# A change to a kernel

A Trainium2 kernel in raw Bass. Each change is traced through the code before it is run; then its result is given, and at the end why.

## The inputs

From the reference program:

~~~python
kernel_name = 'mk_prb_d1_jaxref_r4_b799e8'
~~~

The reference program's inputs, by name, type and shape:

~~~text
L0_attn_x: float32 [16, 1024, 256]
L0_attn_Wq: float32 [256, 256]
L0_attn_bq: float32 [256]
L0_attn_Wk: float32 [256, 256]
L0_attn_bk: float32 [256]
L0_attn_Wv: float32 [256, 256]
L0_attn_bv: float32 [256]
L0_attn_Wo: float32 [256, 256]
L0_attn_bo: float32 [256]
L0_attn_token_positions: int32 [512]
L0_ffn_W_fc: float32 [1024, 256]
L0_ffn_W_proj: float32 [256, 1024]
~~~

## The kernel

This version passes the check below. Parts that the changes do not touch are left out, as marked.

~~~python
from contextlib import ExitStack
import numpy as np
import concourse.bass as bass
from concourse import mybir
F32, F32R, BF16, I32 = mybir.dt.float32, mybir.dt.float32r, mybir.dt.bfloat16, mybir.dt.int32
ALU, ACT, AX = mybir.AluOpType, mybir.ActivationFunctionType, mybir.AxisListType
P = 128
B, S, D = 16, 1024, 256
H, DK, F = 16, 16, 1024
NF = DK // 2
THETA, LN_EPS, SCALE = 10000.0, 1e-5, 1.0 / DK ** 0.5
BETA, THRESHOLD, STEPS = 0.9, 1.0, 5
NT = S // P
G = 512
NG = S // G
KD = D // P
NFT = F // P
NTILE = H // 2
NQUAD = H // 4
VW = DK + 1
BOUND_HALF = 131 / 256
GAP_LIMIT = 64.0 / SCALE
MASKED = -1e30
UNITS = [(0, 0), (3, 0), (2, 0), (1, 0), (0, 1), (7, 1), (6, 1), (5, 1), (4, 1), (1, 1), (2, 1), (3, 1)]
assert sorted(UNITS) == [(kt, g) for kt in range(NT) for g in range(NG) if (g + 1) * G > kt * P]
NU = len(UNITS)
NUNIT = NQUAD * NU
GROUP_END = [n for n in range(NU) if n + 1 == NU or UNITS[n + 1][1] != UNITS[n][1]]
DIAG = [kt // (G // P) == g for kt, g in UNITS]
ND = sum(DIAG)
LAG = 2
NPB = 3
NSLOT = 2
def first_query(kt, g):
    return max(kt * P, g * G)
def width(n):
    kt, g = UNITS[n % NU]
    return (g + 1) * G - first_query(kt, g)
def diag_before(n):
    return n // NU * ND + sum(DIAG[:n % NU])
NFC = NG * NFT
FRONT = 4
MLP_END = NUNIT - 4
def mlp_halves():
    items = [item for i in range(FRONT, NFC) for item in ((0, i), (1, i - 1))] + [(1, NFC - 1)]
    halves = [(c, i, half) for c, i in items for half in range(2)]
    share = [width(n) + G // 2 if n < MLP_END else 0 for n in range(NUNIT + LAG)]
    total, done, steps, taken = sum(share), 0, [], 0
    for n in range(NUNIT + LAG):
        done += share[n]
        upto = len(halves) * done // total
        steps.append(halves[taken:upto])
        taken = upto
    return steps
def spike_thresholds():
    f = np.float32
    def count(y):
        mem, spikes = f(0), 0
        for _ in range(STEPS):
            reset = f(mem - f(THRESHOLD) > 0)
            mem = f(f(f(BETA) * mem + y) - reset * f(THRESHOLD))
            spikes += bool(mem - f(THRESHOLD) > 0)
        return spikes
# ... lines 64 to 72 left out
def layer_kernel(nc, x, wqk, bqk, wv, bv, wfc, wproj, wo, bo, tables, consts, selectors, out):
    edges = spike_thresholds()
    with ExitStack() as ctx:
        KB = 1024
        def here():
            return (nc.sbuf_base + 31) // 32 * 32
        arena_at = here()
        ctx.enter_context(nc.sbuf_tensor("arena", [P, 32 * KB // 4], F32))
        def shared(name, shape, dt, at):
            return nc.alloc_sbuf_tensor_at(name, shape, dt, offset=arena_at + at)
        def sb(name, shape, dt=F32):
            return ctx.enter_context(nc.sbuf_tensor(name, shape, dt))
# ... lines 85 to 137 left out
        recip_dram = nc.dram_tensor("recip_dram", [KD, H // KD, S], F32, kind="Internal").ap()
        pair = [ctx.enter_context(nc.psum_tensor(f"pair{i}", [P, 2, G], F32)) for i in range(4)]
# ... lines 140 to 142 left out
        QK_PAIR = (1, 3, 0, 1)
        v_bank = (pair[3][:, 0, :], pair[2][:, 1, :], pair[2][:, 0, :], pair[3][:, 1, :])
        def sem(name):
            return ctx.enter_context(nc.semaphore(name))
# ... lines 147 to 158 left out
        v_ps, v_copied, v_done = sem("v_ps"), sem("v_copied"), sem("v_done")
        wo_ps, out_done = sem("wo_ps"), sem("out_done")
        out_sent = [sem("out_sent0"), sem("out_sent1")]
        own_done = [sem("own_done0"), sem("own_done1")]
# ... lines 163 to 175 left out
        NMAX = H * NT
        STACK_DMAS = 3 * 2
        HALVES = mlp_halves()
        STEPS_ALL = range(NUNIT + LAG)
        CONTRACTED = {i: n for n in STEPS_ALL for c, i, half in HALVES[n] if c and half}
        XT_AT = {NUNIT - 1: 0, NUNIT: 1}
        Y_AT = {CONTRACTED[g * NFT + NFT - 1]: g for g in range(NG)}
        SPIKES_AT = {CONTRACTED[g * NFT + NFT - 1] + 2 * a + part: (g, a, range(3 * part, 3 * part + 3))
                     for g in range(NG) for a in range(2) for part in range(2)}
        assert max(SPIKES_AT) < NUNIT + LAG
        GROUP_ENDS = {q * NU + n + LAG: (q, g) for q in range(NQUAD) for g, n in enumerate(GROUP_END)}
        STATS_AT, ROOT_AT, XN_AT, BO_AT = 4, 21, 24, 6
        INVERT_AT, DIVIDE_AT = 2 * NU + LAG + 3, 2 * NU + LAG + 9
        stood = sem("stood")
        def alone(eng, s, value):
            eng.wait_ge(s, value)
            eng.sem_inc(stood, 1)
        block = ctx.enter_context(nc.Block())
        @block.sync
        def _(sp):
# ... lines 196 to 206 left out
            def load_x(b, last):
                alone(sp, norm_ps, last + 1)
                sp.dma_start(xn[:, :, :], x[b].rearrange("(t p) d -> p t d", p=P)).then_inc(x_in, 16)
            def load_resid(b):
                sp.dma_start(resid[:, :, :], x[b].rearrange("(t p) d -> p t d", p=P)).then_inc(resid_in, 16)
# ... lines 212 to 224 left out
            def store(b, banks):
                for n in banks:
                    alone(sp, out_done, b * 4 + n + 1)
                    sp.dma_start(out[b].rearrange("(t p) d -> p t d", p=P)[:, 2 * n:2 * n + 2, :],
                                 out_sb[n % 2][:, :, :]).then_inc(out_sent[n % 2], 16)
            def stored(b):
                for s in out_sent:
                    alone(sp, s, (b + 1) * 2 * 16)
            def load_shift(b):
                for n in range(2):
                    if n == 0:
                        sp.wait_ge(norm_used, b + 1)
                    else:
                        alone(sp, shift_in, (b * 2 + 1) * NG * 16)
                        sp.wait_ge(shift_done, b + 1)
                    for g in range(NG):
                        sp.dma_start(q_stack[6:P:64, :, g * G:(g + 1) * G].bitcast(F32),
                                     shift[g * H:(g + 1) * H, :].bitcast(F32)).then_inc(shift_in, 16)
# ... lines 243 to 276 left out
        def _(pool):
            def chained(ins):
                ins.then_inc(ln_step, 1)
# ... lines 280 to 283 left out
            LN_OPS = 5
# ... lines 285 to 298 left out
            def add_bo(b, t):
                if t == 0:
                    pool.wait_ge(resid_in, b * 16 + 16)
                pool.tensor_tensor(resid[:, t, :], resid[:, t, :], bo_sb[:, :], ALU.add).then_inc(xb_done, 1)
            def add_bv(b, tiles):
                for t in tiles:
                    if t % 2 == 0:
                        pool.wait_ge(v_copied, b * 4 + t // 2 + 1)
                    heads = v_sb[:, t, :, 0:DK]
                    pool.tensor_tensor(heads, heads, bv_sb[:, :].rearrange("p (h d) -> p h d", d=DK), ALU.add
                                       ).then_inc(v_done, 1)
            def rotary(b, last):
                for u in range(4):
                    pool.wait_ge(rot_done, b * 4 + u + 1)
                    pool.tensor_tensor(rot[u % 2][:, :, :], rot[u % 2][:, :, :], rot_b[u % 2][:, :, :], ALU.add
                                       ).then_inc(rot_sum, 1)
                    if u == 1:
                        if last is not None:
                            pool.wait_ge(numer_in[1], (last + 1) * 2 * 4 * 16)
                            pool.wait_ge(denom_in, (last + 1) * NQUAD * 16)
                        pool.wait_ge(plane_hi, b * 4 + 2)
                        q, k = (planes[i][:, 0, :, :].bitcast(F32) for i in range(2))
                        pool.tensor_tensor(own_qk[:, 0, :, :], q, k, ALU.mult).then_inc(own_done[0], 1)
            def widest_gap(b):
                alone(pool, gap_done, b + 1)
                pool.partition_all_reduce(gap_all[:, :], gap[:, :], NG * H, bass.bass_isa.ReduceOp.max
                                          ).then_inc(gap_max, 1)
            def h_low(b, i):
                if i >= 2:
                    pool.wait_ge(proj_done, b * NFC + i - 1)
                pool.wait_ge(h_hi_done, b * NFC + i + 1)
                pool.tensor_tensor(h_lo[i % 2][:, :], h_sq[:, :], h_hi[i % 2][:, :].bitcast(F32),
                                   ALU.subtract).then_inc(h_lo_done, 1)
            def mask(b, n):
                alone(pool, exp_done, (b * NUNIT + n) * 2 + 2)
                view = probs[n % NPB][:, :, 0:P]
                pool.affine_select(view, view, [[0, 4], [1, P]], ALU.is_ge, 0.0, base=0,
                                   channel_multiplier=-1).then_inc(mask_done, 1)
            def projection(b, last):
                rotary(b, last)
                add_bv(b, range(4))
                h_low(b, 0)
                h_low(b, 1)
                widest_gap(b)
                for i in range(2, FRONT):
                    h_low(b, i)
            def attention(b, more):
                for n in STEPS_ALL:
                    if n < NUNIT and DIAG[n % NU]:
                        mask(b, n)
                    for c, i, half in HALVES[n]:
                        if not c and half:
                            h_low(b, i)
                    if n < NT // 2:
                        add_bv(b, [NT // 2 + n])
                    if BO_AT <= n < BO_AT + NT:
                        add_bo(b, n - BO_AT)
                    if n == ROOT_AT and more:
                        root(b + 1)
            root(0)
            pool.wait_ge(bias_in, 16 * 2)
            projection(0, None)
            with pool.Fori(0, B - 1) as b:
                attention(b, True)
                projection(b + 1, b)
            attention(B - 1, False)
        @block.scalar
        def _(act):
            def high_xT(b, n):
                g, k = n // 2, n % 2
                act.wait_ge(xT_ps, b * 4 + n + 1)
                act.activation(xT_hi[:, k, g * G:(g + 1) * G], xT_bank[n], ACT.Copy).then_inc(xT_hi_done, 1)
            def high_qk(b, u):
                act.wait_ge(rot_sum, b * 4 + u + 1)
                if u >= 2:
                    act.wait_ge(stacked[u % 2], (b * 2 + 1) * STACK_DMAS * 16)
                    act.wait_ge(own_done[0], b + 1)
                act.activation(planes[u % 2][:, 0, :, :], rot[u % 2][:, :, :], ACT.Copy).then_inc(plane_hi, 1)
                act.activation(squares[:, u, :, :], rot[u % 2][:, :, :], ACT.Square).then_inc(sq_done, 1)
            def take_v(b, n):
                act.wait_ge(v_ps, b * 4 + n + 1)
                act.activation(v_sb[:, 2 * n:2 * n + 2, :, 0:DK], v_bank[n].rearrange(
                    "p (t h d) -> p t h d", t=2, d=DK), ACT.Copy).then_inc(v_copied, 1)
            def rectify(b, i):
                if i >= 1:
                    act.wait_ge(h_lo_done, b * NFC + i)
                act.wait_ge(fc_ps, b * NFC + i + 1)
                act.activation(h_sq[:, :], fc_bank, ACT.Relu).then_inc(relu_done, 1)
            def projection(b):
                high_xT(b, 2)
                high_xT(b, 3)
                high_qk(b, 0)
                high_qk(b, 1)
                for n in range(4):
                    take_v(b, n)
                high_qk(b, 2)
                rectify(b, 0)
                high_qk(b, 3)
                for i in range(1, FRONT):
                    rectify(b, i)
            def attention(b, more):
                for n in STEPS_ALL:
                    if n < NUNIT:
                        w = width(n)
                        if n >= NPB:
                            act.wait_ge(pv_done, b * NUNIT + n - NPB + 1)
                        for pr in range(2):
                            m = 2 * n + pr
                            act.wait_ge(scores_ps, b * 2 * NUNIT + m + 1)
                            act.activation(probs[n % NPB][:, 2 * pr:2 * pr + 2, 0:w], pair[m % NSLOT][:, :, 0:w],
                                           ACT.Exp, scale=SCALE).then_inc(exp_done, 1)
                    for c, i, half in HALVES[n]:
                        if not c and half:
                            rectify(b, i)
                    if more and n in XT_AT:
                        high_xT(b + 1, XT_AT[n])
            for n, (hi, whole) in enumerate(((wqk_hi, wqk_in), (wv_hi, wv_in), (wfc_hi, wfc_in), (wproj_hi, wproj_in))):
                act.wait_ge(w_in[n], 16)
                act.activation(hi[:, :, :], whole[:, :, :], ACT.Copy).then_inc(w_hi, 1)
                if n == 1:
                    for k in range(2):
                        high_xT(0, k)
            projection(0)
            with act.Fori(0, B - 1) as b:
                attention(b, True)
                projection(b + 1)
            attention(B - 1, False)
        @block.vector
        def _(dve):
            dve.memset(k_stack[:, :, :].bitcast(F32), 1.0).then_inc(cleared, 1)
            weights = ((wqk_hi, wqk_lo, wqk_in), (wv_hi, wv_lo, wv_in), (wfc_hi, wfc_lo, wfc_in),
                       (wproj_hi, wproj_lo, wproj_in))
            def low_weight(n):
                hi, lo, whole = weights[n]
                dve.wait_ge(w_hi, n + 1)
                dve.tensor_tensor(lo[:, :, :], whole[:, :, :], hi[:, :, :].bitcast(F32), ALU.subtract).then_inc(w_lo, 1)
            def small_constants():
                dve.wait_ge(consts_in, 16 * 3)
                dve.tensor_copy(sel[:, :], sel_in[:, :]
                                ).then_inc(consts_done, 1)
                dve.tensor_scalar(neg_bqk[:, :], bqk_sb[:, :], -1.0, None, ALU.mult).then_inc(consts_done, 1)
            def statistics(b, t):
                if t == 0:
                    dve.wait_ge(x_in, b * 16 + 16)
                dve.bn_stats(stats[:, t, :], xn[:, t, :]).then_inc(stats_done, 1)
            def variance(b):
                base = b * 6
                dve.wait_ge(stats_done, b * NT + NT)
                dve.tensor_tensor(mean_gap[:, :], stats[:, :, 1], stats[:, :, 4], ALU.subtract).then_inc(vec_step, 1)
                dve.tensor_tensor(mean[:, :], stats[:, :, 1], stats[:, :, 4], ALU.add).then_inc(vec_step, 1)
                dve.tensor_tensor(var[:, :], stats[:, :, 2], stats[:, :, 5], ALU.add).then_inc(vec_step, 1)
                dve.wait_ge(vec_step, base + 3)
                dve.tensor_tensor(mean_gap[:, :], mean_gap[:, :], mean_gap[:, :], ALU.mult).then_inc(vec_step, 1)
                dve.tensor_scalar(mean[:, :], mean[:, :], 0.5, None, ALU.mult).then_inc(vec_step, 1)
                dve.tensor_scalar(var[:, :], var[:, :], 1.0 / D, LN_EPS, ALU.mult, ALU.add).then_inc(vec_step, 1)
                dve.wait_ge(vec_step, base + 6)
                dve.scalar_tensor_tensor(var[:, :], mean_gap[:, :], 0.25, var[:, :], ALU.mult, ALU.add
                                         ).then_inc(var_done, 1)
            def normalise(b, t):
                dve.wait_ge(rstd_done, b + 1)
                dve.tensor_scalar(xn[:, t, :], xn[:, t, :], mean[:, t:t + 1], rstd[:, t:t + 1],
                                  ALU.subtract, ALU.mult).then_inc(xn_done, 1)
            def low_xT(b, n):
                g, k = n // 2, n % 2
                cols = slice(g * G, (g + 1) * G)
                dve.wait_ge(xT_hi_done, b * 4 + n + 1)
                dve.tensor_tensor(xT_lo[:, k, cols], xT_bank[n], xT_hi[:, k, cols].bitcast(F32),
                                  ALU.subtract).then_inc(xT_lo_done, 1)
            def rotate(b, u):
                g, is_k = u // 2, u % 2
                cos, sin = (table[:, n, g * G:(g + 1) * G] for n in range(2))
                even, odd = (pair[QK_PAIR[u]][:, eo, :] for eo in range(2))
                e_bias, o_bias = (bqk_sb[:, 2 * is_k + eo:2 * is_k + eo + 1] for eo in range(2))
                neg_o_bias = neg_bqk[:, 2 * is_k + 1:2 * is_k + 2]
                dve.wait_ge(qk_ps, b * 4 + u + 1)
                if u >= 2:
                    dve.wait_ge(rot_sum, b * 4 + u - 1)
                    dve.wait_ge(sq_done, b * 4 + u - 1)
                    dve.wait_ge(plane_lo, b * 4 + u - 1)
                part = rot[u % 2]
                dve.scalar_tensor_tensor(part[:, 0, :], even, e_bias, cos, ALU.add, ALU.mult)
                dve.scalar_tensor_tensor(part[:, 1, :], even, e_bias, sin, ALU.add, ALU.mult)
                dve.scalar_tensor_tensor(rot_b[u % 2][:, 0, :], odd, neg_o_bias, sin, ALU.subtract, ALU.mult, reverse0=True)
                dve.scalar_tensor_tensor(rot_b[u % 2][:, 1, :], odd, o_bias, cos, ALU.add, ALU.mult).then_inc(rot_done, 1)
            def own_product(b):
                dve.wait_ge(plane_hi, b * 4 + 4)
                q, k = (planes[i][:, 0, :, :].bitcast(F32) for i in range(2))
                dve.tensor_tensor(own_qk[:, 1, :, :], q, k, ALU.mult).then_inc(own_done[1], 1)
            def low_qk(b, u):
                dve.wait_ge(plane_hi, b * 4 + u + 1)
                dve.tensor_tensor(planes[u % 2][:, 1, :, :], rot[u % 2][:, :, :],
                                  planes[u % 2][:, 0, :, :].bitcast(F32), ALU.subtract).then_inc(plane_lo, 1)
            def invert(b, k):
                dve.wait_ge(denom_in, (b * NQUAD + 2 * k + 2) * 16)
                dve.reciprocal(denom[:, :], denom[:, :]).then_inc(recip_done, 1)
            def divide(b, k):
                dve.wait_ge(numer_in[k], (b + 1) * 2 * 4 * 16)
                dve.wait_ge(recip_in, (b * KD + k + 1) * 16)
                dve.tensor_tensor(attn[:, k, :], attn[:, k, :], recip_rows[:, :], ALU.mult).then_inc(attn_done, 1)
            def finish(b, banks):
                for n in banks:
                    if n >= 2:
                        dve.wait_ge(out_sent[n % 2], (b * 2 + 1) * 16)
                    dve.wait_ge(wo_ps, b * 4 + n + 1)
                    dve.tensor_tensor(out_sb[n % 2][:, :, :], pair[n // 2][:, n % 2, :].rearrange(
                        "p (t d) -> p t d", d=D), resid[:, 2 * n:2 * n + 2, :], ALU.add).then_inc(out_done, 1)
            def bound(b):
                dve.wait_ge(norm_ps, b + 1)
                dve.tensor_reduce(bound_max[:, :], norm_bank, AX.X, ALU.max).then_inc(bound_step, 1)
                dve.wait_ge(bound_step, b * 5 + 1)
                for part, to in ((1, q_gap), (2, k_max), (3, k_max1)):
                    dve.tensor_copy(to[:, :], bound_max[32 * part:32 * part + 32, :]).then_inc(bound_step, 1)
                dve.wait_ge(bound_step, b * 5 + 4)
                dve.tensor_tensor(k_max[:, :], k_max[:, :], k_max1[:, :], ALU.max).then_inc(bound_step, 1)
                dve.wait_ge(bound_step, b * 5 + 5)
                dve.scalar_tensor_tensor(gap[:, :], k_max[:, :], BOUND_HALF, q_gap[:, :], ALU.mult, ALU.add
                                         ).then_inc(gap_done, 1)
                dve.tensor_scalar(shift[:, :], norm_bank[0:32, :], k_max[:, 0:1], -BOUND_HALF, ALU.add, ALU.mult
                                  ).then_inc(norm_used, 1)
            def raise_flag(b):
                dve.wait_ge(gap_max, b + 1)
                dve.tensor_scalar(flag[:, :], gap_all[0:1, :], GAP_LIMIT, None, ALU.is_gt).then_inc(flag_done, 1)
            def exact_shift(b):
                flat = pair[0][:, :, :].rearrange("p a q -> p (a q)")
                dve.memset(row_max[:, :, :], 0.0).then_inc(max_step, 1)
                for m in range(NMAX):
                    h, qt = m // NT, m % NT
                    col = qt // (NT // NG) * H + (h % 2) * NTILE + h // 2
                    dve.wait_ge(max_ps, b * (NMAX + 1) + m + 1)
                    dve.tensor_tensor(flat[:, qt * P:(qt + 1) * P], flat[:, qt * P:(qt + 1) * P], causal, ALU.add
                                      ).then_inc(max_step, 1)
                    dve.wait_ge(max_step, b * (NMAX + 1) + m + 2)
                    dve.tensor_reduce(row_max[:, qt, col:col + 1], flat[:, 0:(qt + 1) * P], AX.X, ALU.max
                                      ).then_inc(max_done, 1)
                dve.wait_ge(max_ps, b * (NMAX + 1) + NMAX + 1)
                dve.tensor_tensor(shift[:, :], shift[:, :].bitcast(F32), pair[0][0:NG * H, 0, :], ALU.subtract
                                  ).then_inc(shift_done, 1)
            def settle_shift(b):
                alone(dve, flag_done, b + 1)
                loose = dve.value_load(flag[0:1, 0:1], min_val=0, max_val=1)
                with dve.If(loose > 0):
                    exact_shift(b)
                with dve.Else():
                    dve.sem_inc(max_done, NMAX)
                    dve.sem_inc(max_step, NMAX + 1)
                    dve.sem_inc(shift_done, 1)
            def activate_h(b, i):
                dve.wait_ge(relu_done, b * NFC + i + 1)
                dve.tensor_tensor(h_sq[:, :], h_sq[:, :], h_sq[:, :], ALU.mult).then_inc(sq_h, 1)
                if i >= 2:
                    dve.wait_ge(proj_done, b * NFC + i - 1)
                dve.wait_ge(sq_h, b * NFC + i + 1)
                dve.tensor_copy(h_hi[i % 2][:, :], h_sq[:, :]).then_inc(h_hi_done, 1)
            def spikes(b, g, a, stages):
                base = ((b * NG + g) * 2 + a) * STEPS
                y = y_sb[:, a, :]
                for s in stages:
                    if s == 0:
                        dve.wait_ge(y_copied, b * 4 + g * 2 + a + 1)
                        if g or a:
                            dve.wait_ge(resid_done, b * 4 + g * 2 + a)
                        dve.tensor_scalar(count[:, :], y, edges[s], None, ALU.is_gt).then_inc(spike_step, 1)
                    elif s < STEPS:
                        dve.wait_ge(spike_step, base + s)
                        dve.scalar_tensor_tensor(count[:, :], y, edges[s], count[:, :], ALU.is_gt, ALU.add
                                                 ).then_inc(spike_step, 1)
                    else:
                        dve.wait_ge(xb_done, b * NT + NT)
                        dve.wait_ge(spike_step, base + STEPS)
                        tiles = slice(4 * g + 2 * a, 4 * g + 2 * a + 2)
                        dve.scalar_tensor_tensor(
                            resid[:, tiles, :], count[:, :].rearrange("p (t d) -> p t d", d=D), 1.0 / STEPS,
                            resid[:, tiles, :], ALU.mult, ALU.add).then_inc(resid_done, 1)
            def take_y(b, g):
                dve.wait_ge(proj_done, b * NFC + (g + 1) * NFT)
                if g == 0:
                    dve.wait_ge(xb_done, b * NT + NT)
                else:
                    dve.wait_ge(attn_done, b * KD + 1)
                for a in range(2):
                    dve.tensor_copy(y_sb[:, a, :], proj_bank[:, a, :]).then_inc(y_copied, 1)
            def take_numer(b, quad, g):
                dve.wait_ge(pv_done, b * NUNIT + quad * NU + GROUP_END[g] + 1)
                if g == 0 and quad >= 1:
                    dve.wait_ge(numer_in[(quad - 1) // 2], (b * 2 + (quad - 1) % 2 + 1) * 4 * 16)
                    dve.wait_ge(denom_in, (b * NQUAD + quad) * 16)
                dve.tensor_copy(numer[:, g * G:(g + 1) * G], pv_bank).then_inc(numer_done, 1)
            def projection(b, last):
                low_xT(b, 2)
                rotate(b, 0)
                low_xT(b, 3)
                if last is not None:
                    invert(last, 1)
                rotate(b, 1)
                low_qk(b, 0)
                rotate(b, 2)
                low_qk(b, 1)
                if last is not None:
                    divide(last, 1)
                else:
                    low_weight(2)
                rotate(b, 3)
                low_qk(b, 2)
                if last is None:
                    low_weight(3)
                activate_h(b, 0)
                own_product(b)
                low_qk(b, 3)
                if last is not None:
                    finish(last, range(2))
                activate_h(b, 1)
                bound(b)
                raise_flag(b)
                settle_shift(b)
                if last is not None:
                    finish(last, range(2, 4))
                for i in range(2, FRONT):
                    activate_h(b, i)
            def attention(b, more):
                for n in STEPS_ALL:
                    if n in GROUP_ENDS:
                        take_numer(b, *GROUP_ENDS[n])
                    if n in Y_AT:
                        take_y(b, Y_AT[n])
                    if n in SPIKES_AT:
                        spikes(b, *SPIKES_AT[n])
                    if n == INVERT_AT:
                        invert(b, 0)
                    if n == DIVIDE_AT:
                        divide(b, 0)
                    if more:
                        if STATS_AT <= n < STATS_AT + NT:
                            statistics(b + 1, n - STATS_AT)
                        if n == STATS_AT + NT:
                            variance(b + 1)
                        if XN_AT <= n < XN_AT + NT:
                            normalise(b + 1, n - XN_AT)
                        if n in XT_AT:
                            low_xT(b + 1, XT_AT[n])
                    for c, i, half in HALVES[n]:
                        if not c and half:
                            activate_h(b, i)
            for t in range(NT):
                statistics(0, t)
            variance(0)
            small_constants()
            low_weight(0)
            low_weight(1)
            for t in range(NT):
                normalise(0, t)
            for n in range(2):
                low_xT(0, n)
            dve.wait_ge(table_in, 16)
            dve.wait_ge(consts_done, 2)
            projection(0, None)
            with dve.Fori(0, B - 1) as b:
                attention(b, True)
                projection(b + 1, b)
            attention(B - 1, False)
            invert(B - 1, 1)
            divide(B - 1, 1)
            finish(B - 1, range(4))
        @block.tensor
        def _(pe):
            def split_product(bank, parts):
                for n, (lhsT, rhs) in enumerate(parts):
                    ins = pe.matmul(bank, lhsT, rhs, start=n == 0, stop=n == len(parts) - 1)
                return ins
            def transpose(b, n, last):
                g, k = n // 2, n % 2
                pe.wait_ge(xn_done, b * NT + 4 * g + 4)
                if n == 3:
                    pe.wait_ge(xT_lo_done, b * 4 + 1)
                if n == 0 and last is not None:
                    pe.wait_ge(relu_done, last * NFC + NFC)
                if n == 1 and last is not None:
                    pe.wait_ge(exp_done, (last + 1) * NUNIT * 2 - 1)
                for t in range(4):
                    ins = pe.transpose(xT_bank[n][:, t * P:(t + 1) * P], xn[:, 4 * g + t, k * P:(k + 1) * P], ident)
                ins.then_inc(xT_ps, 1)
            def queries_keys(b, last):
                for u in range(4):
                    g, is_k = u // 2, u % 2
                    cols = slice(g * G, (g + 1) * G)
                    pe.wait_ge(xT_lo_done, b * 4 + (2 if u < 2 else 4))
                    if u == 0 and last is not None:
                        pe.wait_ge(exp_done, (last + 1) * NUNIT * 2)
                    if u == 0:
                        transpose(b, 2, last)
                    if u == 1:
                        transpose(b, 3, last)
                        if last is not None:
                            pe.wait_ge(y_copied, last * 4 + 4)
                    if u == 3:
                        pe.wait_ge(rot_done, b * 4 + 1)
                    for eo in range(2):
                        m = slice((2 * is_k + eo) * P, (2 * is_k + eo + 1) * P)
                        parts = [p for k in range(KD) for p in (
                            (wqk_hi[:, k, m], xT_hi[:, k, cols]), (wqk_lo[:, k, m], xT_hi[:, k, cols]),
                            (wqk_hi[:, k, m], xT_lo[:, k, cols]))]
                        ins = split_product(pair[QK_PAIR[u]][:, eo, :], parts)
                    ins.then_inc(qk_ps, 1)
            def values(b, last):
                for t in range(NT):
                    n = t // 2
                    cols = slice(t * P, (t + 1) * P)
                    if t == 0:
                        pe.wait_ge(rot_done, b * 4 + 2)
                    if t == 4 and last is not None:
                        pe.wait_ge(numer_done, (last + 1) * NQUAD * 2)
                    parts = [p for k in range(KD) for p in (
                        (xT_hi[:, k, cols], wv_hi[:, k, :]), (xT_hi[:, k, cols], wv_lo[:, k, :]),
                        (xT_lo[:, k, cols], wv_hi[:, k, :]))]
                    ins = split_product(v_bank[n][:, (t % 2) * D:(t % 2 + 1) * D], parts)
                    if t % 2:
                        ins.then_inc(v_ps, 1)
            def output(b, next_b, tiles):
                pe.wait_ge(attn_done, b * KD + KD)
                for t in tiles:
                    n = t // 2
                    if next_b is not None and t == 0:
                        pe.wait_ge(rot_done, next_b * 4 + 3)
                    if next_b is not None and t == 4:
                        pe.wait_ge(rot_done, next_b * 4 + 4)
                    ins = split_product(pair[n // 2][:, n % 2, (t % 2) * D:(t % 2 + 1) * D],
                                        [(attn[:, k, t * P:(t + 1) * P], wo_sb[:, k, :]) for k in range(KD)])
                    if t % 2:
                        ins.then_inc(wo_ps, 1)
            def norms(b):
                pe.wait_ge(v_copied, b * 4 + 3)
                pe.wait_ge(sq_done, b * 4 + 4)
                for s in own_done:
                    pe.wait_ge(s, b + 1)
                both = [(g, eo) for g in range(NG) for eo in range(2)]
                split_product(norm_bank[0:32, :], [(by_one[g], squares[:, 2 * g, eo, :]) for g, eo in both])
                split_product(norm_bank[32:64, :], [(by_half[g], squares[:, 2 * g, eo, :]) for g, eo in both]
                              + [(by_minus[g], own_qk[:, g, eo, :]) for g, eo in both])
                split_product(norm_bank[64:96, :], [(by_one_twice, squares[:, 1, eo, :]) for eo in range(2)])
                ins = split_product(norm_bank[96:128, :], [(by_one[1], squares[:, 3, eo, :]) for eo in range(2)])
                ins.then_inc(norm_ps, 1)
            def row_maxima(b, last):
                flat = pair[0][:, :, :].rearrange("p a q -> p (a q)")
                for m in range(NMAX):
                    h, qt = m // NT, m % NT
                    rows = slice(64 * (h % 2), 64 * (h % 2) + 64)
                    if m == 0:
                        pe.wait_ge(shift_in, b * 2 * NG * 16 + NG * 16)
                        if last is not None:
                            pe.wait_ge(out_done, last * 4 + 2)
                        for s in stacked:
                            pe.wait_ge(s, (b + 1) * 2 * STACK_DMAS * 16)
                    else:
                        pe.wait_ge(max_done, b * NMAX + m)
                    for g in range(qt * P // G + 1):
                        w = min(G, (qt + 1) * P - g * G)
                        ins = pe.matmul(flat[:, g * G:g * G + w], q_stack[rows, h // 2, qt * P:(qt + 1) * P],
                                        k_stack[rows, h // 2, g * G:g * G + w], start=True, stop=True)
                    ins.then_inc(max_ps, 1)
                pe.wait_ge(max_done, (b + 1) * NMAX)
                for t in range(NT // NG):
                    for g in range(NG):
                        ins = pe.matmul(pair[0][0:NG * H, 0, t * P:(t + 1) * P], row_max[:, g * (NT // NG) + t, :], ident,
                                        start=g == 0, stop=g == NG - 1)
                ins.then_inc(max_ps, 1)
            def expand(b, i, half):
                g, f = i // NFT, i % NFT
                cols, m = slice(g * G, (g + 1) * G), slice(f * P, (f + 1) * P)
                if half == 0:
                    if i == 0:
                        pe.wait_ge(v_copied, b * 4 + 2)
                    else:
                        pe.wait_ge(relu_done, b * NFC + i)
                k = half
                for n, (w, xT) in enumerate(((wfc_hi, xT_hi), (wfc_lo, xT_hi), (wfc_hi, xT_lo))):
                    ins = pe.matmul(fc_bank, w[:, k, m], xT[:, k, cols], start=half == 0 and n == 0,
                                    stop=half == 1 and n == 2)
                if half:
                    ins.then_inc(fc_ps, 1)
            def contract(b, i, half):
                g, f = i // NFT, i % NFT
                if half == 0:
                    if i == 0:
                        pe.wait_ge(v_copied, b * 4 + 4)
                    pe.wait_ge(h_lo_done, b * NFC + i + 1)
                if f == 0 and g:
                    pe.wait_ge(y_copied, b * 4 + half + 1)
                for a in range(2):
                    t = 2 * half + a
                    cols = slice(t * P, (t + 1) * P)
                    for n, (h, w) in enumerate(((h_hi, wproj_hi), (h_hi, wproj_lo), (h_lo, wproj_hi))):
                        ins = pe.matmul(proj_bank[:, half, a * D:(a + 1) * D], h[i % 2][:, cols], w[:, f, :],
                                        start=f == 0 and n == 0 and a == 0, stop=f == NFT - 1 and n == 2,
                                        skip_group_check=True)
                if half:
                    ins.then_inc(proj_done, 1)
            def whole(step, b, i):
                for half in range(2):
                    step(b, i, half)
            def projection(b, last):
                if last is None:
                    pe.wait_ge(w_lo, 1)
                queries_keys(b, last)
                if last is None:
                    pe.wait_ge(w_lo, 2)
                values(b, last)
                if last is None:
                    pe.wait_ge(w_lo, 3)
                    pe.wait_ge(consts_done, 2)
                whole(expand, b, 0)
                if last is not None:
                    output(last, b, range(4))
                whole(expand, b, 1)
                if last is not None:
                    output(last, b, range(4, 6))
                norms(b)
                if last is None:
                    pe.wait_ge(w_lo, 4)
                whole(contract, b, 0)
                whole(expand, b, 2)
                if last is not None:
                    output(last, b, range(6, NT))
                whole(contract, b, 1)
                alone(pe, flag_done, b + 1)
                loose = pe.value_load(flag[0:1, 0:1], min_val=0, max_val=1)
                with pe.If(loose > 0):
                    row_maxima(b, last)
                with pe.Else():
                    pe.sem_inc(max_ps, NMAX + 1)
                for i in range(3, FRONT):
                    whole(expand, b, i)
                    whole(contract, b, i - 1)
            def scores(b, n, last):
                quad, (kt, g) = n // NU, UNITS[n % NU]
                q0 = first_query(kt, g)
                for pr in range(2):
                    m = 2 * n + pr
                    if m >= NSLOT:
                        pe.wait_ge(exp_done, b * 2 * NUNIT + m - NSLOT + 1)
                    elif last is not None:
                        pe.wait_ge(out_done, last * 4 + 2 * m + 2)
                    for half in range(2):
                        rows = slice(64 * half, 64 * half + 64)
                        tile = 2 * quad + pr
                        ins = pe.matmul(pair[m % NSLOT][:, half, 0:width(n)],
                                        k_stack[rows, tile, kt * P:(kt + 1) * P], q_stack[rows, tile, q0:(g + 1) * G],
                                        start=True, stop=True)
                    ins.then_inc(scores_ps, 1)
            def weigh(b, n):
                quad, (kt, g) = n // NU, UNITS[n % NU]
                q0 = first_query(kt, g)
                first, end = kt == 0, n % NU in GROUP_END
                pe.wait_ge(exp_done, b * 2 * NUNIT + 2 * n + 2)
                if DIAG[n % NU]:
                    pe.wait_ge(mask_done, b * NQUAD * ND + diag_before(n) + 1)
                if n == 0:
                    pe.wait_ge(v_done, b * NT + NT // 2)
                    pe.wait_ge(norm_used, b + 1)
                elif first:
                    pe.wait_ge(numer_done, b * NQUAD * 2 + quad * 2 + g)
                    if n == GROUP_END[0] + 1:
                        pe.wait_ge(v_done, b * NT + NT)
                for i in range(4):
                    ins = pe.matmul(pv_bank[32 * i:32 * i + VW, q0 - g * G:G], v_sb[:, kt, 4 * quad + i, :],
                                    probs[n % NPB][:, i, 0:width(n)], start=first, stop=end, skip_group_check=True)
                ins.then_inc(pv_done, 1)
            def attention(b, last, more):
                for s in stacked:
                    pe.wait_ge(s, (b + 1) * 2 * STACK_DMAS * 16)
                pe.wait_ge(shift_in, (b + 1) * 2 * NG * 16)
                for n in STEPS_ALL:
                    if n < NUNIT:
                        scores(b, n, last)
                    for c, i, half in HALVES[n]:
                        (contract if c else expand)(b, i, half)
                    if more and n in XT_AT:
                        transpose(b + 1, XT_AT[n], b)
                    if n >= LAG:
                        weigh(b, n - LAG)
            pe.wait_ge(consts_in, 16 * 3)
            for n in range(2):
                transpose(0, n, None)
            projection(0, None)
            pe.wait_ge(wo_in, 16)
            with pe.Fori(0, B - 1) as b:
                attention(b, None, True)
                projection(b + 1, b)
            attention(B - 1, None, False)
            output(B - 1, None, range(NT))
def rotary_tables():
    inv_freq = (np.float32(1.0) / np.float32(THETA) ** (np.arange(0, DK, 2, dtype=np.float32) / np.float32(DK))).astype(np.float32)
    angles = np.arange(S, dtype=np.float32)[None, :] * inv_freq[:, None]
    rows = np.tile(np.repeat(np.arange(NF), NTILE), 2)
    return np.stack([np.cos(angles), np.sin(angles)]).astype(np.float32)[:, rows, :]
def fixed_masks():
    i = np.arange(P)
    ident = (i[:, None] == i[None, :]).astype(np.float32)
    causal = np.where(i[None, :] <= i[:, None], 0.0, MASKED).astype(np.float32)
    head = i // 64 * NTILE + i % NTILE
    mine = (head[:, None] == np.arange(H)[None, :]).astype(np.float32)
    zero = np.zeros_like(mine)
    sel = [zero, mine, zero, np.float32(BOUND_HALF) * mine, zero, -mine, zero, mine, mine]
    return np.concatenate([ident, causal], axis=1), np.concatenate(sel, axis=1)
def kernel(**inputs):
    import concourse.bacc as _bacc
    from concourse.bass_utils import run_bass_kernel_spmd as _run
    a = {n.split("_", 1)[1]: np.ascontiguousarray(inputs[n]) for n in inputs}
    half, freq, tile = (v.ravel() for v in np.meshgrid(np.arange(2), np.arange(NF), np.arange(NTILE), indexing="ij"))
    column = (2 * tile + half) * DK + 2 * freq
    order = [column, column + 1]
    laid = {
        "x": a["attn_x"],
        "wqk": np.concatenate([a[w][o].T for w in ("attn_Wq", "attn_Wk") for o in order], axis=1),
        "bqk": np.stack([a[v][o] for v in ("attn_bq", "attn_bk") for o in order], axis=1),
        "wv": a["attn_Wv"].T,
        "bv": a["attn_bv"],
        "wfc": a["ffn_W_fc"].T,
        "wproj": a["ffn_W_proj"].T,
        "wo": a["attn_Wo"].T,
        "bo": a["attn_bo"],
        "tables": rotary_tables(),
        "consts": fixed_masks()[0],
        "selectors": fixed_masks()[1],
    }
    nc = _bacc.Bacc("TRN2", target_bir_lowering=False, num_devices=1, dynamic_dma_scratch_size=1024)
    arrays, args = {}, []
    for name, v in laid.items():
        v = np.ascontiguousarray(v)
        arrays[f"in_{name}"] = v
        args.append(nc.dram_tensor(f"in_{name}", v.shape, mybir.dt.from_np(v.dtype), kind="ExternalInput").ap())
    args.append(nc.dram_tensor("out", (B, S, D), F32, kind="ExternalOutput").ap())
    layer_kernel(nc, *args)
    r = _run(nc, [arrays], core_ids=[0])
    return r.results[0]["out"]
~~~

## The check

Each version is built for the chip and then run in the instruction-level simulator with its race detector on. The run must end, and the outputs must be finite and agree with the reference within bounds. A version can fail by a data race, a semaphore race, a deadlock, NaN or inf, wrong values, a read of memory that it has not written, or a refusal by the build. The simulator fills memory that was never written with NaN and refuses most reads of bytes that still belong to an earlier tile.

## Change 1, to the kernel above

~~~diff
--- before.py
+++ after.py
@@ -610,9 +610,10 @@
                 bound(b)
                 raise_flag(b)
                 settle_shift(b)
+                activate_h(b, 2)
                 if last is not None:
                     finish(last, range(2, 4))
-                for i in range(2, FRONT):
+                for i in range(3, FRONT):
                     activate_h(b, i)
             def attention(b, more):
                 for n in STEPS_ALL:
~~~

### Trace

1. The diff has one hunk, in the vector engine's `projection(b, last)`. `activate_h(b, 2)` moves from after `finish(last, range(2, 4))` to before it, directly after `settle_shift(b)`; the trailing loop becomes `range(3, FRONT)`, which with `FRONT = 4` is i = 3 only. Touched: `h_sq`, `h_hi[0]`, semaphores `relu_done`, `sq_h`, `proj_done`, `h_hi_done` on the moved side; `out_sb[0..1]`, `pair[1]`, `resid`, `wo_ps`, `out_sent`, `out_done` on the delayed side.

2. With `last is None` (batch 0) the vector order is unchanged: `settle_shift`, activate 2, activate 3. Only the calls `projection(b + 1, b)` inside the loop differ.

3. Waits of `activate_h(b, 2)`: `relu_done >= b*NFC + 3`, then `proj_done >= b*NFC + 1`, then `sq_h >= b*NFC + 3`. The last is its own multiply. The first two come from ScalarE and TensorE. Question: does either producer depend on `finish(last, 2..3)`, which now comes later?

4. TensorE order in `projection(b, last)`: queries_keys, values, expand 0, output tiles 0–3, expand 1, output 4–5, norms, contract 0, expand 2, output 6–7, contract 1, `alone(pe, flag_done, b + 1)`, the If, then expand 3, contract 2. `proj_done = b*NFC + 1` comes from contract 0, and `fc_ps = b*NFC + 3` from expand 2. Both stand before the flag wait.

5. Contract 0 waits `v_copied >= b*4 + 4` and `h_lo_done >= b*NFC + 1`; expand 2 waits `relu_done >= b*NFC + 2`. Pool's `h_low(b, 0)` and `h_low(b, 1)` precede `widest_gap`, and need `h_hi_done` 1 and 2 from activates 0 and 1, which stay before `bound`. ScalarE `rectify(b, 2)` waits `h_lo_done >= b*NFC + 2` and `fc_ps >= b*NFC + 3`. None names `out_done` from banks 2 or 3.

6. Output tiles 4–7 on TensorE write `pair[1]`. Their wait is `rot_done >= next_b*4 + 4` at t = 4, given by `rotate(b, 3)`, earlier on VectorE. So expand 2 is not stuck behind banks 2–3 being drained. Nothing in output waits on `out_done`.

7. The flag branch: `row_maxima` waits `out_done >= last*4 + 2`, met by `finish(last, range(2))`, which remains before `bound`. `exact_shift` on VectorE is before the moved call in both versions. The exchange therefore leaves the branch's pairing intact. `row_max` and `pair[0]` are not used by `activate_h`.

8. Does anything needed by `finish(2..3)` depend on VectorE reaching it earlier? It waits `out_sent[n % 2] >= (last*2 + 1)*16`, `wo_ps >= last*4 + 3` and `+ 4`. The stores of banks 0 and 1 follow `out_done` +1, +2, from finish 0–1. Where the sync engine issues `store` and `load_resid` is left out; its printed `store` waits `out_done` per bank, and none of the printed waits names `h_hi_done`.

9. Could sync wait for something blocking activate 2? Activate 2 needs relu 2, h_lo 1 and contract 0. `rectify` on ScalarE comes after `high_qk(b, 2)` and `high_qk(b, 3)`, waiting on `stacked` and `own_done[0]`. Those feed `norms`, and `bound` waits `norm_ps` before the moved call. So they are already passed.

10. Data on `h_sq`: `rectify(b, 3)` overwrites it after `h_lo_done >= b*NFC + 3`, which follows `h_hi_done` +3, so after the copy. Pool's `h_low(b, 2)` waits `proj_done >= b*NFC + 1`, `h_hi_done >= b*NFC + 3`. Moving the activate earlier frees Pool and ScalarE earlier, but the same increments gate them. `h_hi[0]` reuse after contract 0 is held by `proj_done`.

11. What now may run before finish 2–3? Rectify 3 writes `h_sq` from `fc_bank`; expand 3 writes `fc_bank`; contract 2 reads `h_hi[0]`. The aliases of `fc_bank`, `norm_bank` and `xT_bank` are left out, yet `finish(2..3)` reads `pair[1]`, and `fc_bank` is already written by expand 1 and 2 alongside `pair[1]` output. `scores` m = 1 for the next batch writes `pair[1]`. `attention(b, None, True)` passes `last = None`, so no `out_done` wait applies there: what orders it?

12. TensorE reaches scores after contract 2, gated by `h_lo_done >= b*NFC + 3`, thus `h_hi_done` of activate 2. Before, activate 2 followed finish 2–3, so this chain drained `pair[1]`. Now activate 2 precedes it. Contract 3 sits in attention's HALVES. Expand 3 waits relu 2 only. The attention waits on `stacked` and `shift_in`: `shift_in` follows `shift_done`, given in `settle_shift`, before finish.

13. So scores m = 1 may write `pair[1]` while `finish(last, 2..3)` reads it: `m >= NSLOT` is false at m = 0, 1, and `elif last is not None` is false. No increment made after finish 3 lies on TensorE's path to it. `take_v` and `exp_done` add none.

14. Forecast: an unordered PSUM access on `pair[1]` between scores and finish, in each looped batch; a race detector should report it.

Verdict before the run: it fails with a data race (chance of passing: 6 in 100).

### Result

The version failed with a data race.

~~~text
PsumBankConflict: PSUM bank conflict (core 0): PE WRITE(pair1) and the earlier DVE READ(pair1) both use PSUM bank 2, partitions 0-31, and nothing orders them: the earlier instruction is DVE instruction #200 and engine PE is only synchronized with DVE instructions through #199.
Prior Instruction I-3939 : DVE TensorTensor wait:S[wo_ps]>=R[DVE_tmp_2965] out=[dt.float32@out_sb0_64_set:[[512, 128], [1, 512]]] in=[dt.float32@pair1_set:[[1024, 128], [1, 512]], dt.float32@resid_set+1024:[[2048, 128], [1, 512]]] op=AluOpType.add  update:S[out_done]++1
Current Instruction I-4706 :  PE Matmult out=[dt.float32@pair1_set:[[1024, 128], [1, 512]]] in=[dt.float32r@q_stack_set+1024:[[8192, 64], [1, 512]], dt.float32r@k_stack_set+1024:[[8192, 64], [1, 128]]] start_tensor_calc=True stop_tensor_calc=True tile_size=(64, 128) tile_position=(0, 0) 
~~~

## Trying a fix

Step 13 found it. The DVE read is bank n = 2 of `finish` (`pair1`, `resid` at 1024); the PE write is `scores` n = 0, m = 1 (tile 1 of `q_stack` and `k_stack`). That write needs its own `out_done` wait, since `last` is None there.

~~~diff
--- before.py
+++ after.py
@@ -836,6 +836,6 @@
                     if m >= NSLOT:
                         pe.wait_ge(exp_done, b * 2 * NUNIT + m - NSLOT + 1)
-                    elif last is not None:
-                        pe.wait_ge(out_done, last * 4 + 2 * m + 2)
+                    elif m == 1:
+                        pe.wait_ge(out_done, b * 4)
                     for half in range(2):
                         rows = slice(64 * half, 64 * half + 64)
~~~

Before attention of batch b, exactly b * 4 `out_done` increments are due, so the wait covers both halves of `pair[1]`; at b = 0 it passes at once. `pair[0]` stays ordered through `flag_done`. Deadlock is unlikely: in the passing version contract 2 already depended on the same finish. The remaining risk is a left-out use of `resid` or `out_sb` on sync that relied on the old order. Chance of passing: 88 in 100.

The patched version passed the check.

The pass confirms that `wait_ge(out_done, b * 4)` orders the `pair[1]` write; the patched version was not run on a chip. It cures the fault and keeps the early `activate_h(b, 2)`. It also holds the `half` 0 write, and what follows it on TensorE, for finish 3, though that finish reads only the other half of `pair[1]`. "Needs its own `out_done` wait" is too narrow: one after contract 2 in `projection` orders it too. The `resid` and `out_sb` risk was a guess at left-out lines.

## Why change 1 failed

The rule is in the message and the Trainium skill's PSUM page: two engines must not use a bank and quadrant at once. Before the change, TensorE's `contract(b, 2)` waited through Pool's `h_low(b, 2)` for the copy in `activate_h(b, 2)`, which stood after both finishes. `activate_h(b, 3)` still does, but `contract(b, 3)` comes after `scores` of step 0. A chip could raise the collision error or give wrong data; not run.

The trace in hindsight. The forecast was right, and steps 12 and 13 decided it. The message adds what the trace did not state: bank 2 and the one-instruction gap.

Step 14 is false in "in each looped batch": batch 0 is in the loop, but it follows `projection(0, None)`, which has no finish. The batches exposed are 1 to 15, the last of them outside the loop.

Steps 8 and 11 rested partly on left-out lines (sync's order, the `fc_bank` alias). The failing run stopped at its first conflict and could not settle them; the patched version passed, and no fault showed there. Step 6 leaves out a wait: every `output` call also waits `attn_done`, which `divide(last, 1)` completes earlier on VectorE, so its conclusion stands. Step 9 is too broad: `rectify(b, 0)` stands before `high_qk(b, 3)`, and in ScalarE's `projection` only rectify 1 to 3 come after both; the relu 2 it needs is among these.

To carry over. When an operation that signals is moved ahead of another on the same engine, check which consumers used its signal as proof that the other had finished, especially where their own direct wait is dead code (`last` passed as `None`).
